# A change to a kernel

A Trainium2 kernel in raw Bass. Each change is traced through the code before it is run; then its result is given, and at the end why.

## The kernel

This version passes the check below. Parts that the changes do not touch are left out, as marked.

~~~python
from contextlib import ExitStack
import concourse.bass as bass
from concourse import mybir
F32 = mybir.dt.float32
F32R = mybir.dt.float32r
BF16 = mybir.dt.bfloat16
I32 = mybir.dt.int32
U32 = mybir.dt.uint32
ALU = mybir.AluOpType
ACT = mybir.ActivationFunctionType
AX = mybir.AxisListType
P = 128
BATCH, TOK, CH = 4, 512, 64
TXT = 77
D = 2 * CH
TT = TOK // P
TILES = TT + 1
T = TOK + TXT
ROWS = [P] * TT + [TXT]
NEG = -1.0e30
DQ = CH // 8
UNITS = 4 * TT
# ... lines 23 to 27 left out
FH, FD = 2, 64
# ... lines 29 to 43 left out
def fusion_kernel(nc, A, out):
    ctx = ExitStack()
    with ctx:
# ... lines 47 to 62 left out
        ident = sb("ident", [P, P])
# ... lines 64 to 69 left out
        hhalf = sb("hhalf", [P, FH])
# ... lines 71 to 75 left out
        qkg = sb("qkg", [P, FH])
# ... lines 77 to 125 left out
        xT = sb1("xT", [P, TOK])
# ... lines 127 to 132 left out
        nmax = sb1("nmax", [P, UNITS])
        psum_e = sb1("psum_e", [P, UNITS])
        rsum = sb1("rsum", [P, UNITS])
# ... lines 136 to 189 left out
        lqbd = sb2("lqbd", [P, 2, 2, P])
        la = sb2("la", [P, 2, LH, P])
        lo = sb2("lo", [P, 2, 4, P])
        lsbd = sb2("lsbd", [P, 2, LH * LV])
        linear_part.close()
        w2_h = sb("w2_h", [P, E * EK, D], F32R)
        w2_l = sb("w2_l", [P, E * EK, D], F32R)
        attention_part = ExitStack()
        def sb3(name, shape, dt=F32):
            return attention_part.enter_context(nc.sbuf_tensor(name, shape, dt))
        BANK_LQ, BANK_LTXT, BANK_LK, BANK_LV = 0, 1, 2, 3
        COL_LK, COL_LQ = P, 2 * P
        TILE_ORDER = [3, 4, 2, 1, 0]
        FU = 2 * FH * TILES
        kv = sb3("kv", [P, 2, TILES, 2 * D])
        sq = sb3("sq", [P, 2, TILES, D])
        ss = sb3("ss", [P, 2, TILES, FH])
        ssr = sb3("ssr", [P, 2, TILES, FH])
        sqT = sb3("sqT", [P, 2, TP])
        ssq = sb3("ssq", [P, 2, TILES, FH])
        rq = sb3("rq", [P, 2, TILES, FH])
        fq = sb3("fq", [P, 2, FH, T])
# ... lines 212 to 218 stand in the diff
        frs = sb3("frs", [P, FU])
        foT = sb3("foT", [P, 2, T])
        attention_part.close()
        hid = sb("hid", [P, 4, TOK])
        hid_h = sb("hid_h", [P, 2, EK, TOK], F32R)
        hid_l = sb("hid_l", [P, 2, EK, TOK], F32R)
        gated = sb("gated", [P, 2, TOK])
        acc = sb("acc", [P, TOK])
        gimg_d = nc.dram_tensor("gimg_d", (E * BATCH * TT, P), F32).ap()
        gtxt_d = nc.dram_tensor("gtxt_d", (E * len(TXT_ROWS), P), F32).ap()
        gimg_rows = gimg_d.rearrange("(e t) p -> e (t p)", e=E)
        gtxt_rows = gtxt_d.rearrange("(e t) p -> e (t p)", e=E)
        ps = ctx.enter_context(nc.psum_tensor("ps", [P, 8, 512], F32))
        psf = ps[:, :, :].rearrange("p b n -> p (b n)")
        def banks(first, width, rows_=P):
            return psf[0:rows_, first * 512:first * 512 + width]
        S = {}
        for n in ("""const_pool x_loaded qk_weights qk_repeated qk_high params txt_ids txt_embed params_later setup_psum setup_done
                  proj_full xT_ready q_ready k_ready va_ready vb_ready
                  score_full max_ready prob_ready probT_full probT_ready batch_done oT_ready out_full out_done
                  wq_loaded wk_loaded wv_loaded wo_loaded w1_loaded w2_loaded
                  tx_stat tx_rstd tx_resid tx_norm tx_normT tx_hT tx_k tx_q tx_v tx_kbd tx_qs tx_vs
                  tx_score tx_shift tx_exp tx_pt tx_pT tx_pv tx_ctx tx_ct tx_cT tx_o
                  tx_f1 tx_g tx_f2 seq_tok
                  block_params l_weights e_loaded e_high e_split l_wT l_wT_done
                  stat_tok stat_h
# ... lines 245 to 251 stand in the diff
        gate_in = [sem(f"gate_in{e}") for e in range(E)]
        AT_NORM1, AT_TURN1, AT_PROJECT = 1, 2, 3
        AT_SCORES = [4, 5, 6, 7]
        AT_TURN = [5, 6, 7, 8]
        AT_VALUES = [6, 7, 8, 9]
        AT_CTX_TURN, AT_OUT, AT_NORM2, AT_TURN2, AT_UP, AT_DOWN = 10, 11, 12, 15, 16, 17
        AT_SPLIT = 14
        BATCHES = UNITS // 4
# ... lines 260 to 267 stand in the diff
        BANK_TX = 4
        BANK_TV, BANK_TQ, BANK_TK = 5, 6, 7
        BANK_TY, BANK_TPT, BANK_TC = 5, 6, 7
        BANKS_UP = [5, 6, 7, 4]
        def unit(n):
            batch, m = divmod(n, 4)
            return 2 * (batch // 2) + m % 2, 2 * (batch % 2) + m // 2
        block = ctx.enter_context(nc.Block())
        def nth(turn, per_turn, k):
            return turn * per_turn + k
        def add_bias(pool, rows_, l):
            pool.tensor_tensor(tx_res[:, :, :], tx[:, :, :],
                               rows_[:, bass.ds(l, 1), :].broadcast_to([TXT, BATCH, D]), ALU.add).then_inc(S["tx_resid"], 1)
        @block.sync
        def _(sp):
            tokw = [("w1", 0, 0), ("w4", 0, 1), ("w7", 1, 2), ("w10", 1, 3)]
            tokk = [("w2", 0, 0), ("w5", 1, 1), ("w8", 1, 2), ("w11", 0, 3)]
            tokv = [("w3", 0, 0), ("w6", 1, 1), ("w9", 1, 2), ("w12", 0, 3)]
            sp.dma_start(x_in[:, :, :], A["x"][0].rearrange("(t p) c s -> p t (c s)", p=P)).then_inc(S["x_loaded"], 16)
            sp.dma_start(tok_idx[:, :], A["x_txt"].rearrange("b s -> s b"), allow_slow_non_contiguous=True).then_inc(S["txt_ids"], 16)
            sp.wait_ge(S["const_pool"], 1)
# ... lines 289 to 343 left out
            for h in range(FH):
                load("l_weights", vrow_f[VEC["qn"]:VEC["qn"] + 1, h * FD:(h + 1) * FD], A["L0_ffn_qn_g"].unsqueeze(0))
                load("l_weights", vrow_f[VEC["kn"]:VEC["kn"] + 1, h * FD:(h + 1) * FD], A["L0_ffn_kn_g"].unsqueeze(0))
# ... lines 347 to 386 left out
        def _(pool):
            pool.memset(w_qk_in[:, :, :, :], 0.0)
            pool.memset(w_tv[:, :], 0.0)
            pool.memset(ident[:, :], 0.0)
            pool.drain().then_inc(S["const_pool"], 1)
            pool.affine_select(out=ident[:, :], in_=ident[:, :], compare_op=ALU.not_equal, fill=1.0,
# ... lines 393 to 477 left out
            deviations(slice(TT, TILES_ALL, TILES), BATCH)
            for s in range(2):
                linear_input(s * TILES + TT).then_inc(S["la_norm_txt"], 1)
            for p in range(PAIRS):
                for i in range(TILES):
                    for s in range(2):
# ... lines 484 to 489 left out
                        r = ROWS[i]
# ... lines 491 to 525 left out
            for p in range(PAIRS):
                ten = lambda buffer: buffer[:, 0:FH * TILES].rearrange("p (t h) -> p t h", h=FH)
# ... lines 528 to 541 left out
                for k in range(EK):
                    part = slice((p * EK + k) * EK, (p * EK + k + 1) * EK)
# ... lines 544 to 547 left out
                for s in range(2):
                    pool.wait_ge(S["y_high"], nth(p, 2, s + 1))
                    for cols in (bass.ds((2 * p + s) * TOK, TOK), bass.ds(BATCH * TOK + (2 * p + s) * TXT, TXT)):
                        op = pool.tensor_tensor(y_l[:, cols], y_all[:, cols], y_h[:, cols].bitcast(F32), ALU.subtract)
                    op.then_inc(S["y_split"], 1)
        @block.tensor
        def _(pe):
            def transpose(dst, src, rows_in):
                return pe.transpose(dst, src, ident[0:rows_in, 0:rows_in])
# ... lines 557 to 560 left out
                mm.then_inc(S["proj_full"], 1)
            def tok_project_qk(b):
                pe.wait_ge(S["xT_ready"], nth(b, 1, 1))
                for k, bank in enumerate((BANK_Q, BANK_K)):
                    pe.matmul(ps[:, bank, :], w_qk[:, k, :, :].rearrange("p a r -> p (a r)"), xT[:, :], start=True, stop=True).then_inc(S["proj_full"], 1)
            def tok_project_v(b):
                for half in range(2):
                    if half == 1:
                        pe.wait_ge(S["out_done"], nth(b, BATCHES, 1))
                    for t in range(2):
                        tile_ = 2 * half + t
                        mm = pe.matmul(ps[:, BANK_V + half, t * 256:(t + 1) * 256], xT[:, tile_ * P:(tile_ + 1) * P],
                                       w_tv[:, :], start=True, stop=True)
                    mm.then_inc(S["proj_full"], 1)
            def tok_scores(b, n):
                a, i = unit(n)
                if n == 0:
                    pe.wait_ge(S["q_ready"], nth(b, 1, 1))
                    pe.wait_ge(S["k_ready"], nth(b, 1, 1))
                if n >= 2:
                    pe.wait_ge(S["prob_ready"], nth(b, UNITS, n - 1))
# ... lines 582 to 593 stand in the diff
            def tok_batch_values(b, k, j):
                if j == 0:
                    pe.wait_ge(S["probT_ready"], nth(b, UNITS, 4 * k + 4))
                    pe.wait_ge(S["out_done"], nth(b, BATCHES, k + 1))
                for h in range(2):
                    a = 2 * (k // 2) + h
                    mm = pe.matmul(ps[h * CH:(h + 1) * CH, BANK_O, 0:2 * P], v_tok[:, j, a * CH:(a + 1) * CH], probT[:, k % 2, h, j, :],
                                   start=(j == 0), stop=(j == TT - 1))
                if j == TT - 1:
                    mm.then_inc(S["batch_done"], 1)
            def tok_turn_back(b, k):
                pe.wait_ge(S["oT_ready"], nth(b, BATCHES, k + 1))
# ... lines 606 to 614 stand in the diff
                    mm = transpose(ps[:, BANK_TX, b * TXT:(b + 1) * TXT], tx_n[:, b, :], TXT)
                mm.then_inc(S["tx_normT"], 1)
            def txt_project(l):
                pe.wait_ge(S["tx_hT"], nth(l, 2, 1))
                pe.wait_ge(S["wk_loaded"], nth(l, 16, 16))
                pe.matmul(ps[:, BANK_TK, 0:SEQ4], w_k[:, :], hT[:, :], start=True, stop=True).then_inc(S["tx_k"], 1)
                pe.wait_ge(S["wq_loaded"], nth(l, 16, 16))
                pe.matmul(ps[:, BANK_TQ, 0:SEQ4], w_q[:, :], hT[:, :], start=True, stop=True).then_inc(S["tx_q"], 1)
                pe.wait_ge(S["wv_loaded"], nth(l, 16, 16))
                for b in range(BATCH):
                    mm = pe.matmul(ps[0:TXT, BANK_TV, b * D:(b + 1) * D], hT[:, b * TXT:(b + 1) * TXT], w_v[:, :], start=True, stop=True)
                mm.then_inc(S["tx_v"], 1)
            def txt_scores(l, b):
                if b == 0:
                    pe.wait_ge(S["tx_qs"], nth(l, 1, 1))
                    pe.wait_ge(S["tx_vs"], nth(l, 1, 1))
                else:
                    pe.wait_ge(S["tx_shift"], nth(l, BATCH, b))
                pe.wait_ge(S["tx_kbd"], nth(l, BATCH, b + 1))
                for g in range(2):
                    pe.matmul(ps[0:TXT, BANK_TX + g, 0:HALF], tqT[:, b * TXT:(b + 1) * TXT],
                              kbd[:, b, g * HALF:(g + 1) * HALF], start=True, stop=False)
# ... lines 637 to 662 left out
                mm.then_inc(S["tx_ct"], 1)
            def txt_out(l):
                pe.wait_ge(S["tx_cT"], nth(l, 1, 1))
                pe.wait_ge(S["wo_loaded"], nth(l, 16, 16))
                for b in range(BATCH):
                    mm = pe.matmul(ps[0:TXT, BANK_TY, b * D:(b + 1) * D], cT[:, b * TXT:(b + 1) * TXT], w_o[:, :], start=True, stop=True)
                mm.then_inc(S["tx_o"], 1)
            def txt_up(l):
                pe.wait_ge(S["tx_hT"], nth(l, 2, 2))
                pe.wait_ge(S["w1_loaded"], nth(l, 16, 16))
                for j in range(KT):
                    pe.matmul(ps[:, BANKS_UP[j], 0:SEQ4], w_1[:, j * P:(j + 1) * P], hT[:, :], start=True, stop=True).then_inc(S["tx_f1"], 1)
            def txt_down(l):
                pe.wait_ge(S["tx_g"], nth(l, KT, KT))
                pe.wait_ge(S["w2_loaded"], nth(l, 16, 16))
                for b in range(BATCH):
                    for j in range(KT):
                        mm = pe.matmul(ps[0:TXT, BANK_TY, b * D:(b + 1) * D], gact[:, j, b * TXT:(b + 1) * TXT],
                                       w_2[:, j, :], start=(j == 0), stop=(j == KT - 1))
                mm.then_inc(S["tx_f2"], 1)
            def first_loop_turn(t, last=False):
                tok_project_v(t)
# ... lines 685 to 691 stand in the diff
                        txt_project(t)
                    if n in AT_VALUES:
                        txt_values(t, AT_VALUES.index(n))
                    if n in AT_SCORES:
                        txt_scores(t, AT_SCORES.index(n))
                    if n in AT_TURN:
                        txt_turn_probs(t, AT_TURN.index(n), 0)
                    if n == AT_CTX_TURN:
                        txt_turn_ctx(t)
                    if n == AT_OUT:
                        txt_out(t)
                    if n == UNITS and not last:
                        tok_turn_x(t + 1)
                    if n == UNITS and last:
                        pe.wait_ge(S["l_weights"], 16 * (4 + 4 + 2 * FH))
                        for k in range(4):
                            mm = transpose(ps[:, BANK_XT, k * P:(k + 1) * P], w_lraw[:, k, :], P)
                        mm.then_inc(S["l_wT"], 1)
                    if n == AT_TURN2:
                        txt_turn_norm(t, 2)
                    if 1 <= n <= UNITS:
                        tok_turn(t, n - 1)
                    if n == UNITS + 1 and not last:
                        tok_project_qk(t + 1)
                    if n == UNITS + 1 and last:
# ... lines 717 to 728 left out
                    if n in AT_BATCH_BACK:
                        tok_turn_back(t, AT_BATCH_BACK.index(n))
                    if n in AT_TURN:
                        txt_turn_probs(t, AT_TURN.index(n), 1)
# ... lines 733 to 753 left out
            def turn_linear(p, s, tiles):
                for i in tiles:
                    r = ROWS[i]
# ... lines 757 to 759 left out
            def turn_tiles(s):
                for i in range(TILES):
                    r = ROWS[i]
# ... lines 763 to 766 left out
            PAIR_ROWS = P // 4
            def la_scores(p, s, i):
                r = ROWS[i]
# ... lines 770 to 772 left out
                for g in range(4):
                    rows_ = slice(g * PAIR_ROWS, (g + 1) * PAIR_ROWS)
                    mm = pe.matmul(ps[0:r, BA + g, 0:2 * r], lk[rows_, s, i * P:i * P + r],
                                   lqbd[rows_, s, :, 0:r], start=True, stop=True)
                mm.then_inc(S["la_at"], 1)
            def la_outputs(p, s, i):
                r = ROWS[i]
                bank = BO + s
                if i >= 1:
                    pe.wait_ge(S["la_sbd"], nth(p, 2 * TT, 2 * (i - 1) + s + 1))
                    pe.wait_ge(S["seq_tile"], nth(p, 2 * TILES, 2 * (i - 1) + s + 1))
                    for g in range(4):
                        pe.matmul(ps[:, bank, g * r:(g + 1) * r], lsbd[:, s, g * P:(g + 1) * P], lq[:, s, i * P:i * P + r],
                                  start=(g == 0), stop=False, skip_group_check=True)
                pe.wait_ge(S["la_masked"], nth(p, 2 * TILES, 2 * i + s + 1))
                for h in range(LH):
                    p0, g = LV * (h % 2), h // 2
                    mm = pe.matmul(ps[p0:p0 + LV, bank, g * r:(g + 1) * r], lv[0:r, s, i, h * LV:(h + 1) * LV],
                                   la[0:r, s, h, 0:r], start=(i == 0 and h < 2), stop=True, skip_group_check=True)
                mm.then_inc(S["la_ot"], 1)
            def la_state(p, s, i):
                if i >= 1:
                    pe.wait_ge(S["la_sbd"], nth(p, 2 * TT, 2 * (i - 1) + s + 1))
                for g in range(4):
                    rows_ = slice(g * PAIR_ROWS, (g + 1) * PAIR_ROWS)
                    mm = pe.matmul(ps[rows_, BS + s, 0:2 * LV], lktok[:, s, i, rows_], lv[:, s, i, 2 * g * LV:2 * (g + 1) * LV],
                                   start=(i == 0), stop=(i == TT - 1), skip_group_check=True)
                mm.then_inc(S["la_state"], 1)
            def la_project(p, s, i):
                r = ROWS[i]
# ... lines 803 to 807 left out
            for p in range(PAIRS):
# ... lines 809 to 840 left out
                def spread(dst, s, i):
                    r = ROWS[i]
# ... lines 843 to 884 left out
                            la_state(p, s, i)
                for s in range(2):
                    la_project(p, s, TT)
            pe.wait_ge(S["lin_free"], BATCH + 2)
            pe.wait_ge(S["block_params"], 16 * (6 + E))
            units = [(i, h, s) for i in TILE_ORDER for h in range(FH) for s in range(2)]
            def fa_scores(p, n):
                i, h, s = units[n]
                r, width = ROWS[i], min((i + 1) * P, T)
                if n >= 2:
                    pe.wait_ge(S["fa_exp"], nth(p, FU, n - 1))
                else:
                    pe.wait_ge(S["fa_qT"], nth(p, 2 * FH, FH * (s + 1)))
                    pe.wait_ge(S["fa_kT"], nth(p, 2, s + 1))
                    pe.wait_ge(S["fa_ssq_sb"], nth(p, 2, s + 1))
                lhsT = fq[:, s, h, i * P:i * P + r]
                for c, w in ((0, min(width, 512)), (512, width - 512)):
                    if w > 0:
                        pe.matmul(ps[0:r, 4 * s + c // 512, 0:w], lhsT, fk[:, s, c:c + w],
                                  start=True, stop=False, skip_group_check=True)
                c0 = 4 * s * 512 + i * P
# ... lines 906 to 912 stand in the diff
                pe.wait_ge(S["fa_pn"], nth(p, FU, n + 1))
                if n >= 2:
                    wait_pT(p, n - 2)
                for j in range(i + 1):
# ... lines 917 to 934 stand in the diff
                    pe.wait_ge(S["y_done"], nth(p, 2, s + 1))
                    pe.wait_ge(S["fa_xn"], nth(p, 2, s + 1))
                    turn_tiles(s).then_inc(S["fa_xT"], 1)
                for s in range(2):
                    pe.wait_ge(S["fa_hT"], nth(p, 2, s + 1))
                    for i in range(TILES):
                        if i >= 2:
                            pe.wait_ge(S["fa_kv_sb"], nth(p, 2 * TILES, s * TILES + i - 1))
                        pe.matmul(ps[:, 4 * s + 2 + i % 2, 0:2 * D], sT[:, s, i * P:(i + 1) * P], w_fqkv[:, D:3 * D],
                                  start=True, stop=True).then_inc(S["fa_kv"], 1)
                    wide(4 * s, w_fqkv[:, 0:D], sT[:, s, :], TP).then_inc(S["fa_q"], 1)
                for s in range(2):
                    pe.wait_ge(S["fa_sqT"], nth(p, 2, s + 1))
                    for i in range(TILES):
                        mm = pe.matmul(ps[:, 4 * s + 1, 2 * P + FH * i:2 * P + FH * (i + 1)], sqT[:, s, i * P:(i + 1) * P], hhalf[:, :],
                                       start=True, stop=True)
                    mm.then_inc(S["fa_ssq"], 1)
                for s in range(2):
                    pe.wait_ge(S["fa_norm"], nth(p, 2, s + 1))
                    for i in range(TILES):
                        r = ROWS[i]
                        c0 = (4 * s + 2) * 512 + i * P
                        mm = transpose(psf[:, c0:c0 + r], kv[0:r, s, i, 0:D], r)
                    mm.then_inc(S["fa_T"], 1)
                for n in range(FU + 3):
                    if n < FU:
# ... lines 961 to 968 stand in the diff
            pe.wait_ge(S["y_done"], BATCH + 2)
            pe.wait_ge(S["e_split"], BATCH)
            for j, r in enumerate([P] * (BATCH * TT) + TXT_ROWS):
                mm = pe.matmul(ps[0:r, 7, j * E:(j + 1) * E], y_all[:, j * P:j * P + r], w_gate[:, :], start=True, stop=True)
            mm.then_inc(S["g_ps"], 1)
            pe.wait_ge(S["y_split"], BATCH)
            pe.wait_ge(S["w2_split"], PAIRS)
            def turn_gates():
                pe.wait_ge(S["g_ready"], 1)
                transpose(ps[:, 6, 0:P], gate_img[:, :, :].rearrange("p e t -> p (e t)"), P)
                transpose(ps[0:E * len(TXT_ROWS), 6, P:2 * P], gate_txt[:, :, :].rearrange("p e t -> p (e t)"), P).then_inc(S["g_turned"], 1)
            def experts(c, rows, cols, first=False):
                width = sum(rows)
                def up(e):
                    for f in range(EK):
                        n = e * EK + f
                        if n >= 4:
                            pe.wait_ge(S["up_done"], nth(c, E * EK, n - 3))
                        for k, (w, y) in enumerate(((w1_h, y_h), (w1_h, y_l), (w1_l, y_h))):
                            mm = pe.matmul(ps[:, n % 4, 0:width], w[:, e, f * P:(f + 1) * P], y[:, cols], start=(k == 0), stop=(k == 2))
                        mm.then_inc(S["up"], 1)
# ... lines 990 to 1012 left out
            experts(0, [P] * TT, slice(0, TOK), first=True)
            with pe.Fori(1, BATCH) as c:
                experts(c, [P] * TT, bass.ds(c * TOK, TOK))
            experts(BATCH, TXT_ROWS, slice(BATCH * TOK, POS))
            turn_back(BATCH, TXT_ROWS)
        @block.vector
        def _(dve):
# ... lines 1020 to 1033 left out
            def tok_max(b, n):
                dve.wait_ge(S["score_full"], nth(b, UNITS, n + 1))
                dve.tensor_reduce(nmax[:, n:n + 1], ps[:, n % 2, :], AX.X, ALU.max, negate=True).then_inc(S["max_ready"], 1)
            def tok_out(b, k):
                s, i0, units_ = k // 2, 2 * (k % 2), slice(4 * k, 4 * k + 4)
                dve.wait_ge(S["prob_ready"], nth(b, UNITS, 4 * k + 4))
# ... lines 1040 to 1106 left out
            def first_loop_turn(t, last=False):
                for n in range(UNITS + 2):
                    if 2 <= n < UNITS:
# ... lines 1110 to 1121 left out
                    if n in AT_VALUES:
                        txt_context(t, AT_VALUES.index(n))
                    if n in AT_SCORES:
                        txt_shift(t, AT_SCORES.index(n))
# ... lines 1126 to 1133 left out
                    if n == UNITS + 1 and not last:
                        tok_queries_keys(t + 1)
                    if n in AT_BATCH_OUT:
                        tok_out(t, AT_BATCH_OUT.index(n))
                    if AT_NORM2 <= n < AT_NORM2 + 2:
                        normalise_part(t, 2, n - AT_NORM2)
                    if n == UNITS + 1:
# ... lines 1141 to 1160 left out
            for part in range(3):
                cols = slice(part * DQ, (part + 1) * DQ)
# ... lines 1163 to 1169 left out
            dve.tensor_reduce(hhalf[:, :], hmask[:, :].rearrange("p (h j) -> p h j", h=FH), AX.X, ALU.add)
# ... lines 1171 to 1197 left out
            def la_cols(text):
                return slice(TOK, T) if text else slice(0, TOK)
# ... lines 1200 to 1242 left out
            def la_mask(p, s, i):
                r = ROWS[i]
# ... lines 1245 to 1254 left out
            def la_residual(p, s, i):
                r = ROWS[i]
# ... lines 1257 to 1320 left out
            for h in range(FH):
                rows_ = slice(h * FD, (h + 1) * FD)
                dve.scalar_tensor_tensor(qkg[rows_, h:h + 1], vcol_f[rows_, VEC["qn"]:VEC["qn"] + 1], FD ** 0.5,
                                         vcol_f[rows_, VEC["kn"]:VEC["kn"] + 1], ALU.mult, ALU.mult)
            dve.drain()
            units = [(i, h, s) for i in TILE_ORDER for h in range(FH) for s in range(2)]
            def rowmax(p, n):
                i, h, s = units[n]
                r, width = ROWS[i], min((i + 1) * P, T)
                dve.wait_ge(S["fa_s"], nth(p, FU, n + 1))
                dve.tensor_reduce(fnm[0:r, n:n + 1], banks(4 * s, width, r), AX.X, ALU.max, negate=True)
                dve.drain()
                if n < 2:
                    dve.wait_ge(S["fa_rq"], nth(p, 2, s + 1))
                dve.tensor_tensor(fnb[0:r, n:n + 1], fnm[0:r, n:n + 1], rq[0:r, s, i, h:h + 1], ALU.mult).then_inc(S["fa_max"], 1)
            def scale(p, n):
                i, h, s = units[n]
                r, width = ROWS[i], min((i + 1) * P, T)
                dve.wait_ge(S["fa_exp"], nth(p, FU, n + 1))
                dve.reciprocal(frs[0:r, n:n + 1], fsum[0:r, n:n + 1])
                dve.drain()
# ... lines 1342 to 1358 stand in the diff
                    dve.tensor_scalar(sT[:, s, 0:T], banks(4 * s, T), vcol_f[:, VEC["fg"]:VEC["fg"] + 1],
                                      vcol_f[:, VEC["fc"]:VEC["fc"] + 1], ALU.mult, ALU.add).then_inc(S["fa_hT"], 1)
                def lengths(s):
                    for i in range(TILES):
                        dve.wait_ge(S["fa_kv_sb"], nth(p, 2 * TILES, s * TILES + i + 1))
                        dve.tensor_tensor(sq[:, s, i, :], kv[:, s, i, 0:D], kv[:, s, i, 0:D], ALU.mult)
                    dve.drain()
                    dve.tensor_reduce(ss[:, s, :, :], sq[:, s, :, :].rearrange("p t (h d) -> p t h d", d=FD), AX.X, ALU.add).then_inc(S["fa_ss"], 1)
                def head_queries(s):
                    dve.wait_ge(S["fa_q"], nth(p, 2, s + 1))
                    for h in range(FH):
                        dve.tensor_scalar(fq[:, s, h, :], banks(4 * s, T), qkg[:, h:h + 1], None, ALU.mult).then_inc(S["fa_qT"], 1)
                for s in range(2):
                    lengths(s)
                    head_queries(s)
                for s in range(2):
                    dve.wait_ge(S["fa_rs"], nth(p, 2, s + 1))
                    k4 = kv[:, s, :, 0:D].rearrange("p t (h d) -> p t h d", d=FD)
                    dve.tensor_tensor(k4, k4, ssr[:, s, :, :].unsqueeze(3).broadcast_to([P, TILES, FH, FD]), ALU.mult).then_inc(S["fa_norm"], 1)
                for s in range(2):
# ... lines 1379 to 1391 stand in the diff
                        op = dve.tensor_copy(y_h[:, cols], y_all[:, cols])
                    op.then_inc(S["y_high"], 1)
            dve.memset(lg[:, :, :], 0.0)
            dve.wait_ge(S["g_ps"], 1)
            dve.drain()
            for rows_, t0, t1 in ((P, 0, GT - 1), (TXT_ROWS[-1], GT - 1, GT)):
                dve.tensor_tensor(lg[0:rows_, t0:t1, :], ps[0:rows_, 7, t0 * E:t1 * E].rearrange("p (t e) -> p t e", e=E),
                                  gb_r[0:rows_, :].unsqueeze(1).broadcast_to([rows_, t1 - t0, E]), ALU.add)
            dve.drain()
            dve.tensor_reduce(lgm[:, :], lg[:, :, :], AX.X, ALU.max, negate=True)
            dve.drain()
            dve.tensor_tensor(lg[:, :, :], lg[:, :, :], lgm[:, :].unsqueeze(2).broadcast_to([P, GT, E]), ALU.add).then_inc(S["g_shift"], 1)
            dve.wait_ge(S["g_exp"], 1)
            dve.tensor_reduce(lgm[:, :], lg[:, :, :], AX.X, ALU.add)
            dve.drain()
            dve.reciprocal(lgm[:, :], lgm[:, :])
            dve.drain()
            for part, t0, t1 in ((gate_img, 0, BATCH * TT), (gate_txt, BATCH * TT, GT)):
                op = dve.tensor_tensor(part[:, :, :].rearrange("p e t -> p t e"), lg[:, t0:t1, :],
                                       lgm[:, t0:t1].unsqueeze(2).broadcast_to([P, t1 - t0, E]), ALU.mult)
            op.then_inc(S["g_ready"], 1)
# ... lines 1413 to 1474 left out
        def _(act):
            def tok_exp(b, n):
                act.wait_ge(S["max_ready"], nth(b, UNITS, n + 1))
                if n >= 2:
                    act.wait_ge(S["probT_full"], nth(b, UNITS, n - 1))
                act.activation(prob[:, n % 2, :], ps[:, n % 2, :], ACT.Exp, bias=nmax[:, n:n + 1],
                               accum_out=psum_e[:, n:n + 1]).then_inc(S["prob_ready"], 1)
            def tok_probT(b, n):
                act.wait_ge(S["probT_full"], nth(b, UNITS, n + 1))
# ... lines 1484 to 1487 left out
                act.activation(probT[:, k % 2, m % 2, :, i * P:(i + 1) * P], ps[:, BANK_T, :].rearrange("p (j t) -> p j t", j=TT),
                               ACT.Copy).then_inc(S["probT_ready"], 1)
            def tok_oT(b, k):
                act.wait_ge(S["batch_done"], nth(b, BATCHES, k + 3))
                act.activation(oT[:, :], ps[:, BANK_O, 0:2 * P], ACT.Copy).then_inc(S["oT_ready"], 1)
# ... lines 1493 to 1495 left out
            def txt_pT(l, b, g):
                act.wait_ge(S["tx_pt"], nth(l, 2 * BATCH, 2 * b + g + 1))
                act.activation(tpT[:, b, g * HALF:(g + 1) * HALF], ps[0:TXT, BANK_TPT, 0:HALF], ACT.Copy).then_inc(S["tx_pT"], 1)
# ... lines 1499 to 1503 left out
            def tok_xT(b):
                act.wait_ge(S["proj_full"], nth(b, 5, 1))
                act.activation(xT[:, :], ps[:, BANK_XT, :], ACT.Copy).then_inc(S["xT_ready"], 1)
            def tok_high(b):
                for k, (high, bank) in enumerate(((q_high, BANK_Q), (k_high, BANK_K))):
                    act.wait_ge(S["proj_full"], nth(b, 5, k + 2))
                    act.activation(high[:, :], ps[:, bank, :], ACT.Copy).then_inc(S["qk_high"], 1)
            def first_loop_turn(t, last=False):
                act.wait_ge(S["proj_full"], nth(t, 5, 4))
                act.activation(v_tok[:, 0:2, :], ps[:, BANK_V, :], ACT.Copy).then_inc(S["va_ready"], 1)
                act.wait_ge(S["proj_full"], nth(t, 5, 5))
                act.activation(v_tok[:, 2:4, :], ps[:, BANK_V + 1, :], ACT.Copy).then_inc(S["vb_ready"], 1)
                for n in range(UNITS + 2):
                    if n < UNITS:
# ... lines 1518 to 1521 left out
                    if n in AT_BATCH_BACK:
                        tok_oT(t, AT_BATCH_BACK.index(n))
                    if n in AT_TURN:
                        txt_pT(t, AT_TURN.index(n), 0)
                    if n == AT_CTX_TURN:
                        act.wait_ge(S["tx_ct"], nth(t, 1, 1))
                        act.activation(cT[:, :], ps[:, BANK_TX, 0:SEQ4], ACT.Copy).then_inc(S["tx_cT"], 1)
                    if n == UNITS and not last:
                        tok_xT(t + 1)
                    if n == UNITS and last:
                        act.wait_ge(S["l_wT"], 1)
                        act.activation(w_lT[:, 0:4 * P], ps[:, BANK_XT, :], ACT.Copy).then_inc(S["l_wT_done"], 1)
                    if 1 <= n <= UNITS:
                        tok_probT(t, n - 1)
                    if n in AT_TURN:
                        txt_pT(t, AT_TURN.index(n), 1)
                    if n in AT_SCORES:
                        txt_exp(t, AT_SCORES.index(n))
                    if n == AT_UP:
                        txt_gelu(t)
                    if n == UNITS + 1 and not last:
                        tok_high(t + 1)
                    if n == UNITS + 1 and last:
                        act.wait_ge(S["l_wT"], 2)
                        act.activation(w_lT[:, 4 * P:6 * P], ps[:, BANK_Q, 0:2 * P], ACT.Copy)
                        act.activation(w_loT[:, 0:2, :], ps[:, BANK_Q, 2 * P:4 * P].rearrange("p (g n) -> p g n", g=2), ACT.Copy).then_inc(S["l_wT_done"], 1)
                        act.wait_ge(S["l_wT"], 3)
                        act.activation(w_loT[:, 2:4, :], ps[:, BANK_XT, 0:2 * P].rearrange("p (g n) -> p g n", g=2), ACT.Copy)
                        act.activation(vcol_f[:, :], ps[:, BANK_XT, 2 * P:2 * P + NVEC[1]], ACT.Copy).then_inc(S["l_wT_done"], 1)
# ... lines 1551 to 1557 left out
            with act.Fori(0, PAIRS) as p:
                for s in range(2):
                    act.wait_ge(S["la_normT"], nth(p, 4, s + 1))
                    act.activation(sT[:, s, 0:TOK], ps[:, 4 * s, :], ACT.Copy).then_inc(S["la_hT"], 1)
                def exps(s, text):
                    cols = slice(TOK, T) if text else slice(0, TOK)
# ... lines 1564 to 1566 left out
                def values(i):
                    for s in range(2):
                        act.wait_ge(S["la_vfull"], nth(p, 2 * TILES, 2 * i + s + 1))
                        act.activation(lv[:, s, i, :], ps[:, 4 * s + BANK_LV, :], ACT.Copy).then_inc(S["la_vdone"], 1)
                def keys(s):
                    act.wait_ge(S["la_ktps"], nth(p, 2, s + 1))
                    act.activation(lktok[:, s, :, :], ps[:, 4 * s + BANK_LK, :].rearrange("p (t d) -> p t d", t=TT), ACT.Copy).then_inc(S["la_ktok"], 1)
                exps(0, 0)
                for s in range(2):
                    act.wait_ge(S["la_normT"], nth(p, 4, s + 3))
                    act.activation(sT[:, s, TOK:T], ps[:, 4 * s + BANK_LTXT, 0:TXT], ACT.Copy).then_inc(S["la_hT"], 1)
# ... lines 1578 to 1580 left out
                exps(0, 1)
                exps(1, 1)
                keys(0)
                values(2)
                keys(1)
                values(3)
                values(4)
                for i in range(TILES):
                    for s in range(2):
                        r = ROWS[i]
                        act.wait_ge(S["la_ot"], nth(p, 2 * TILES, 2 * i + s + 1))
                        act.activation(lo[:, s, :, 0:r], ps[:, s, 0:4 * r].rearrange("p (g t) -> p g t", g=4), ACT.Copy).then_inc(S["la_lo"], 1)
            act.sem_inc(S["y_done"], 2)
            units = [(i, h, s) for i in TILE_ORDER for h in range(FH) for s in range(2)]
            def exp(p, n):
                i, h, s = units[n]
                r, width = ROWS[i], min((i + 1) * P, T)
                act.wait_ge(S["fa_max"], nth(p, FU, n + 1))
                if n >= 2:
                    act.wait_ge(S["fa_pn"], nth(p, FU, n - 1))
                act.activation(fp[0:r, s, 0:width], banks(4 * s, width, r), ACT.Exp, bias=fnb[0:r, n:n + 1], scale=rq[0:r, s, i, h:h + 1],
                               accum_out=fsum[0:r, n:n + 1]).then_inc(S["fa_exp"], 1)
# ... lines 1603 to 1625 stand in the diff
                        act.wait_ge(S["fa_kv"], nth(p, 2 * TILES, s * TILES + i + 1))
                        act.activation(kv[:, s, i, :], ps[:, 4 * s + 2 + i % 2, 0:2 * D], ACT.Copy).then_inc(S["fa_kv_sb"], 1)
                for s in range(2):
                    act.wait_ge(S["fa_qT"], nth(p, 2 * FH, FH * (s + 1)))
                    act.activation(sqT[:, s, :], banks(4 * s, TP), ACT.Square).then_inc(S["fa_sqT"], 1)
                for s in range(2):
                    act.wait_ge(S["fa_T"], nth(p, 2, s + 1))
                    act.activation(fk[:, s, :], banks(4 * s + 2, T), ACT.Copy).then_inc(S["fa_kT"], 1)
# ... lines 1634 to 1640 stand in the diff
                for s in range(2):
                    act.wait_ge(S["y_ps"], nth(p, 2, s + 1))
                    act.activation(y_all[:, bass.ds((2 * p + s) * TOK, TOK)], ps[:, 4 * s, :], ACT.Copy)
                    act.activation(y_all[:, bass.ds(BATCH * TOK + (2 * p + s) * TXT, TXT)], ps[:, 4 * s + 1, 0:TXT], ACT.Copy).then_inc(S["y_done"], 1)
            act.wait_ge(S["g_shift"], 1)
            act.activation(lg[:, :, :], lg[:, :, :], ACT.Exp).then_inc(S["g_exp"], 1)
            def experts(c, width):
                for n in range(E * EK):
                    e, f = divmod(n, EK)
                    act.wait_ge(S["up"], nth(c, E * EK, n + 1))
                    if n >= 4:
                        act.wait_ge(S["hid_split"], nth(c, E * EK, n - 3))
                    if f == 0 and e >= 2:
                        act.wait_ge(S["down"], nth(c, E, e - 1))
                    bias = vcol_f[:, VEC["eb"] + n:VEC["eb"] + n + 1]
                    op = act.activation(hid[:, n % 4, 0:width], ps[:, n % 4, 0:width], ACT.Gelu_apprx_tanh, bias=bias)
                    if f < EK - 1:
                        op = act.activation(hid_h[:, e % 2, f, 0:width], ps[:, n % 4, 0:width], ACT.Gelu_apprx_tanh, bias=bias)
                    op.then_inc(S["up_done"], 1)
            with act.Fori(0, BATCH) as c:
                experts(c, TOK)
            experts(BATCH, BATCH * TXT)
# ... lines 1663 to 1677 left out
~~~

## The check

Each version is built for the chip and then run in the instruction-level simulator with its race detector on. The run must end, and the outputs must be finite and agree with the reference within bounds. A version can fail by a data race, a semaphore race, a deadlock, NaN or inf, wrong values, a read of memory that it has not written, or a refusal by the build. The simulator fills memory that was never written with NaN and refuses most reads of bytes that still belong to an earlier tile. The race detector takes semaphore waits and drains, with what follows from them, as order. Queue order serves between TensorE's matmuls and transposes, except in the row-tile case below; on another engine it does not order a compute instruction's write after an earlier compute instruction's read, whatever the distance. It also counts as data races, when nothing orders them, two engines on one PSUM bank and 32-partition quadrant, reads included; two matmuls from different row tiles of one tiling mode into one bank and quadrant; and two Pool instructions in which different Q7 cores both read or both write the same 16 partitions, the cores being counted from each operand's start partition. A wait on an engine's compute instruction covers its earlier compute instructions. Most reads of SBUF or PSUM bytes last written under another tensor's name are refused, padding included.

## Change 1, to the kernel above

~~~diff
--- before.py
+++ after.py
@@ -212,7 +212,7 @@
         fk = sb3("fk", [P, 2, T])
         fp = sb3("fp", [P, 2, T])
         fpn = sb3("fpn", [P, 2, T])
-        fpT = sb3("fpT", [P, 2, 512])
+        fpT = sb3("fpT", [P, 2, FH, 512])
         fnm = sb3("fnm", [P, FU])
         fnb = sb3("fnb", [P, FU])
         fsum = sb3("fsum", [P, FU])
@@ -245,7 +245,7 @@
                   la_norm la_norm_txt la_normT la_hT la_qk la_min la_exp la_feat la_vfull la_vdone la_qz la_den la_rden la_rT la_q
                   la_ktps la_ktok la_qbd la_at la_masked la_ot la_lo la_state la_sbd la_y seq_tile lin_free
                   fa_xn fa_xT fa_hT fa_kv fa_kv_sb fa_q fa_sqT fa_ssq fa_ssq_sb fa_rq fa_ss fa_rs fa_norm fa_T fa_qT fa_kT fa_s fa_max fa_exp fa_pn
-                  fa_pt fa_pT_act fa_pT_dve fa_o fa_oT y_ps y_done y_high y_split
+                  fa_pt fa_pT_act fa_o fa_oT y_ps y_done y_high y_split
                   g_ps g_shift g_exp g_ready g_turned g_row g_kept txt_moved w2_split
                   up up_done hid_split down acc_used acc_done y_turned chunk_done stored""").split():
             S[n] = sem(n)
@@ -260,8 +260,7 @@
         AT_BATCH_VALUES = [[5, 6, 7, 8], [10, 10, 11, 11], [13, 13, 14, 14], [17, 17, 17, 17]]
         AT_BATCH_BACK = [9, 12, 15]
         AT_BATCH_OUT = [9, 12, 15]
-        BANK_WARM = 6
-        WARM = {1: 2, 2: 1}
+        WARM = {0: 2, 1: 1, 8: 1, 11: 1, 14: 1}
         HALF = HEADS * TXT // 2
         BANK_XT, BANK_Q, BANK_K, BANK_V = 0, 1, 0, 2
         BANK_S, BANK_T, BANK_O = 0, 2, 3
@@ -582,12 +581,14 @@
                 rows_ = slice(32 * a, 32 * a + 3 * DQ)
                 pe.matmul(ps[:, BANK_S + n % 2, :], qT[rows_, i * P:(i + 1) * P], kT[rows_, :], start=True, stop=True).then_inc(S["score_full"], 1)
             def tok_turn(b, n):
-                pe.wait_ge(S["prob_ready"], nth(b, UNITS, n + 1))
                 if n == 0:
                     pe.wait_ge(S["va_ready"], nth(b, 1, 1))
                     pe.wait_ge(S["vb_ready"], nth(b, 1, 1))
                 else:
                     pe.wait_ge(S["probT_ready"], nth(b, UNITS, n))
+                for _ in range(WARM.get(n, 0)):
+                    pe.matmul(ps[:, BANK_T, :], ident[:, :], xT[:, :], start=True, stop=True)
+                pe.wait_ge(S["prob_ready"], nth(b, UNITS, n + 1))
                 for j in range(TT):
                     mm = transpose(ps[:, BANK_T, j * P:(j + 1) * P], prob[:, n % 2, j * P:(j + 1) * P], P)
                 mm.then_inc(S["probT_full"], 1)
@@ -606,9 +607,6 @@
                 for i in range(2):
                     mm = transpose(ps[:, BANK_O, (2 + i) * P:(3 + i) * P], oT[:, i * P:(i + 1) * P], P)
                 mm.then_inc(S["out_full"], 1)
-            def keep_warm(n):
-                for _ in range(WARM.get(n, 0)):
-                    pe.matmul(ps[:, BANK_WARM, :], ident[:, :], xT[:, :], start=True, stop=True)
             def txt_turn_norm(l, k):
                 pe.wait_ge(S["tx_norm"], nth(l, 2, k))
                 for b in range(BATCH):
@@ -685,7 +683,6 @@
                 for n in range(UNITS + 2):
                     if n < UNITS:
                         tok_scores(t, n)
-                    keep_warm(n)
                     if n == AT_TURN1:
                         txt_turn_norm(t, 1)
                     if n == AT_PROJECT:
@@ -906,7 +903,7 @@
                 pe.matmul(psf[0:r, c0:c0 + r], identb[0:r, 0:r], causalb[0:r, 0:r],
                           start=False, stop=True, skip_group_check=True).then_inc(S["fa_s"], 1)
             def wait_pT(p, n):
-                pe.wait_ge(S["fa_pT_act" if n % 2 == 0 else "fa_pT_dve"], nth(p, FU // 2, n // 2 + 1))
+                pe.wait_ge(S["fa_pT_act"], nth(p, FU, n + 1))
             def fa_turn(p, n):
                 i, h, s = units[n]
                 r = ROWS[i]
@@ -917,18 +914,18 @@
                     c = ROWS[j]
                     mm = transpose(ps[0:c, 4 * s + 2, j * r:(j + 1) * r], fpn[0:r, s, j * P:j * P + c], r)
                 mm.then_inc(S["fa_pt"], 1)
-            def fa_values(p, n):
-                i, h, s = units[n]
+            def fa_values(p, k, s):
+                i = TILE_ORDER[k]
                 r = ROWS[i]
-                wait_pT(p, n)
-                k = TILE_ORDER.index(i)
-                if h == 0 and k >= 1:
+                wait_pT(p, 4 * k + 2 + s)
+                if k >= 1:
                     pe.wait_ge(S["fa_oT"], nth(p, 2 * TILES, 2 * (k - 1) + s + 1))
                 for j in range(i + 1):
                     c = ROWS[j]
-                    mm = pe.matmul(ps[:, 4 * s + 3, h * P:h * P + r],
-                                   kv[0:c, s, j, D:2 * D], fpT[0:c, s, j * r:(j + 1) * r],
-                                   start=(j == 0), stop=(j == i))
+                    for h in range(FH):
+                        rows_ = slice(h * FD, (h + 1) * FD)
+                        mm = pe.matmul(ps[rows_, 4 * s + 3, 0:r], kv[0:c, s, j, D + h * FD:D + (h + 1) * FD],
+                                       fpT[0:c, s, h, j * r:(j + 1) * r], start=(j == 0), stop=(j == i), skip_group_check=True)
                 mm.then_inc(S["fa_o"], 1)
             with pe.Fori(0, PAIRS) as p:
                 for s in range(2):
@@ -961,8 +958,8 @@
                         fa_scores(p, n)
                     if 2 <= n <= FU + 1:
                         fa_turn(p, n - 2)
-                    if n >= 3:
-                        fa_values(p, n - 3)
+                    if n >= 5 and (n - 5) % 4 < 2:
+                        fa_values(p, (n - 5) // 4, (n - 5) % 4)
                 for s in range(2):
                     pe.wait_ge(S["fa_oT"], nth(p, 2 * TILES, 2 * TT + s + 1))
                     wide(4 * s, w_fo[:, :], foT[:, s, :]).then_inc(S["y_ps"], 1)
@@ -1342,17 +1339,6 @@
                 if n >= 2:
                     dve.wait_ge(S["fa_pt"], nth(p, FU, n - 1))
                 dve.tensor_scalar(fpn[0:r, s, 0:width], fp[0:r, s, 0:width], frs[0:r, n:n + 1], None, ALU.mult).then_inc(S["fa_pn"], 1)
-            def copy_pT(p, n):
-                i, h, s = units[n]
-                r = ROWS[i]
-                dve.wait_ge(S["fa_pt"], nth(p, FU, n + 1))
-                if n >= 2:
-                    dve.wait_ge(S["fa_o"], nth(p, FU, n - 1))
-                if i < TT:
-                    dve.tensor_copy(fpT[:, s, 0:(i + 1) * r], ps[:, 4 * s + 2, 0:(i + 1) * r]).then_inc(S["fa_pT_dve"], 1)
-                else:
-                    dve.tensor_copy(fpT[:, s, 0:TT * r], ps[:, 4 * s + 2, 0:TT * r])
-                    dve.tensor_copy(fpT[0:r, s, TT * r:(TT + 1) * r], ps[0:r, 4 * s + 2, TT * r:(TT + 1) * r]).then_inc(S["fa_pT_dve"], 1)
             with dve.Fori(0, PAIRS) as p:
                 for s in range(2):
                     dve.wait_ge(S["fa_xT"], nth(p, 2, s + 1))
@@ -1379,13 +1365,11 @@
                     dve.wait_ge(S["fa_ssq"], nth(p, 2, s + 1))
                     dve.tensor_scalar(ssq[:, s, :, :], ps[:, 4 * s + 1, 2 * P:2 * P + FH * TILES].rearrange("p (t h) -> p t h", h=FH),
                                       1e-12, None, ALU.add).then_inc(S["fa_ssq_sb"], 1)
-                for n in range(FU + 2):
+                for n in range(FU + 1):
                     if n < FU:
                         rowmax(p, n)
                     if 1 <= n <= FU:
                         scale(p, n - 1)
-                    if n >= 2 and (n - 2) % 2 == 1:
-                        copy_pT(p, n - 2)
                 for s in range(2):
                     dve.wait_ge(S["y_done"], nth(p, 2, s + 3))
                     for cols in (bass.ds((2 * p + s) * TOK, TOK), bass.ds(BATCH * TOK + (2 * p + s) * TXT, TXT)):
@@ -1603,23 +1587,21 @@
             def copy_pT(p, n):
                 i, h, s = units[n]
                 r = ROWS[i]
+                k = n // 4
                 act.wait_ge(S["fa_pt"], nth(p, FU, n + 1))
-                if n >= 2:
-                    act.wait_ge(S["fa_o"], nth(p, FU, n - 1))
+                if k >= 1:
+                    act.wait_ge(S["fa_o"], nth(p, 2 * TILES, 2 * (k - 1) + s + 1))
                 if i < TT:
-                    act.activation(fpT[:, s, 0:(i + 1) * r], ps[:, 4 * s + 2, 0:(i + 1) * r], ACT.Copy).then_inc(S["fa_pT_act"], 1)
+                    act.activation(fpT[:, s, h, 0:(i + 1) * r], ps[:, 4 * s + 2, 0:(i + 1) * r], ACT.Copy).then_inc(S["fa_pT_act"], 1)
                 else:
-                    act.activation(fpT[:, s, 0:TT * r], ps[:, 4 * s + 2, 0:TT * r], ACT.Copy)
-                    act.activation(fpT[0:r, s, TT * r:(TT + 1) * r], ps[0:r, 4 * s + 2, TT * r:(TT + 1) * r], ACT.Copy).then_inc(S["fa_pT_act"], 1)
+                    act.activation(fpT[:, s, h, 0:TT * r], ps[:, 4 * s + 2, 0:TT * r], ACT.Copy)
+                    act.activation(fpT[0:r, s, h, TT * r:(TT + 1) * r], ps[0:r, 4 * s + 2, TT * r:(TT + 1) * r], ACT.Copy).then_inc(S["fa_pT_act"], 1)
             def copy_oT(p, n):
                 i, h, s = units[n]
                 if h == FH - 1:
                     r = ROWS[i]
-                    act.wait_ge(S["fa_o"], nth(p, FU, n + 1))
-                    for k in range(FH):
-                        rows_ = slice(k * FD, (k + 1) * FD)
-                        op = act.activation(foT[rows_, s, i * P:i * P + r], ps[rows_, 4 * s + 3, k * P:k * P + r], ACT.Copy)
-                    op.then_inc(S["fa_oT"], 1)
+                    act.wait_ge(S["fa_o"], nth(p, 2 * TILES, 2 * (n // 4) + s + 1))
+                    act.activation(foT[:, s, i * P:i * P + r], ps[:, 4 * s + 3, 0:r], ACT.Copy).then_inc(S["fa_oT"], 1)
             with act.Fori(0, PAIRS) as p:
                 for s in range(2):
                     for i in range(TILES):
@@ -1634,7 +1616,7 @@
                 for n in range(FU + 4):
                     if n < FU:
                         exp(p, n)
-                    if 2 <= n < FU + 2 and (n - 2) % 2 == 0:
+                    if 2 <= n < FU + 2:
                         copy_pT(p, n - 2)
                     if n >= 4:
                         copy_oT(p, n - 4)
~~~

### Trace

1. The diff, in order.
 - `fpT` becomes `[P, 2, FH, 512]`: 8192 bytes a partition instead of 4096.
 - Semaphore `fa_pT_dve` is dropped.
 - `BANK_WARM` goes; `WARM` is now keyed by the `n` of `tok_turn`.
 - `tok_turn`: the `prob_ready` wait moves below new warm matmuls into `BANK_T` (2), which read `ident` and `xT`.
 - `keep_warm` and its call are removed.
 - `wait_pT` counts `fa_pT_act` per unit, `nth(p, FU, n + 1)`.
 - `fa_values(p, k, s)` writes bank `4*s+3` in two partition halves; `fa_o` now counts 10 a turn.
 - The PE loop calls it for `n >= 5 and (n - 5) % 4 < 2`.
 - DVE `copy_pT` goes and its loop shrinks to `FU + 1`.
 - ACT `copy_pT` runs for all 20 units, with a new `fa_o` wait.
 - `copy_oT` becomes one activation over 128 partitions.

2. Space. The attention part grows by 4096 bytes. It closes before `hid` is allocated, so the peak is the larger of the two. Many sizes are left out, so no total can be formed. The shifted tensors overlay other bytes of closed earlier parts. PE waits `lin_free` before starting, and the printed ACT and DVE writes follow `fa_*` increments from PE.

3. Does a warm matmul overwrite bank 2 while it is in use? `BANK_T` is also `BANK_V`. For n = 0 the matmul sits after `va_ready`, which ACT raises on its copy out of `ps[:, BANK_V, :]`. For n = 1, 8, 11, 14 it sits after `probT_ready` at `nth(b, UNITS, n)`, raised by the ACT copy of unit n-1 out of `BANK_T`. No printed reader remains. The transposes for unit n follow on the same queue and cover all 512 columns (4 of 128). Both use all 128 rows, so one row tile is involved, and each overwrites. Closed.

4. Could `xT` be rewritten under a warm read? The last warm is in `tok_turn(t, 14)`, issued in loop trip n = 15. `tok_turn_x(t + 1)` comes at n = 16, and `tok_xT` waits `proj_full` at `nth(b, 5, 1)`, the first increment of that batch. An increment on a PE matmul or transpose covers earlier PE matmuls and transposes, as matmuls complete in program order by the Trainium skill's TensorE page. Before the first read, `tok_project_qk` has waited `xT_ready`. Moving `prob_ready` down leaves it ahead of the transposes that read `prob`. Closed.

5. Units are `n = 4k + 2h + s`. PE calls: n = 5 gives (0,0), n = 6 gives (0,1), n = 9 gives (1,0), n = 21 gives (4,0), n = 22 gives (4,1). The range stops at 22, so all ten calls happen. `wait_pT(p, 4 * k + 2 + s)` asks for counts 3, 4, 7, ..., 19, 20. ACT raises the count once per unit in order, so count 3 covers units 0 and 2, both heads of s = 0; count 4 covers units 1 and 3. Each call has both heads' data.

6. Is there a cycle? `copy_pT(4)` on ACT (trip 6) waits `fa_pt` 5 and `fa_o` 1. PE raises `fa_o` 1 at n = 5 and `fa_pt` 5 at n = 6. The n = 5 call waits `fa_pT_act` 3, from `copy_pT(2)` in ACT trip 4, behind `exp(4)`; that needs `fa_s` 5 from PE n = 4 and `fa_pn` 3. `copy_pT(5)` (trip 7) needs `fa_o` 2 from PE n = 6, where `fa_values(0,1)` waits count 4 from `copy_pT(3)`, ACT trip 5. `exp(6)` needs `fa_pn` 5; `scale(4)` needs `fa_exp` 5 and `fa_pt` 3, both earlier. PE n = 9 waits count 7 (ACT trip 8, needing `fa_turn(6)` at PE n = 8) and `fa_oT` 1 from `copy_oT(2)`, ACT trip 6, which needs `fa_o` 1. At the end, `copy_pT(19)` in trip 21 needs `fa_turn(19)` at PE n = 21, ahead of the n = 22 wait for count 20; `copy_oT(19)` in trip 23 needs `fa_o` 10. Every wait points backwards.

7. Can ACT overwrite `fpT` before PE has read it? For unit 6 (k = 1, h = 1, s = 0) the wait is `fa_o` 2*0+0+1 = 1, from `fa_values(0,0)`, whose increment follows all its matmuls on both heads. For k = 0 there is no wait; in the next p the previous reader is `fa_values(4, s)`. `copy_oT(18)` and `copy_oT(19)` waited `fa_o` 9 and 10 on the same ACT queue in the previous turn, so the order is carried by waits. Closed.

8. Bank `4*s+2`: `fa_turn(n)` calls `wait_pT(p, n - 2)`, so unit 6 waits count 5, i.e. `copy_pT(4)`, the last reader of that s. DVE no longer reads this bank. At the next p, the `fa_kv` matmuls come after PE has waited count 20. Closed.

9. Bank `4*s+3`: for k ≥ 1 PE waits `fa_oT` `2*(k-1)+s+1`; `copy_oT` raises it at units 4k+2 and 4k+3, in s order, so count 3 is (k=1, s=0). For k = 0 the earlier user is the `fa_T` transpose output read into `fk`, behind `fa_kT`, which `fa_scores` waits for at n = 0 and 1. Ten increments a turn fit the unchanged final wait `2 * TT + s + 1` (9, 10).

10. The two heads interleave open groups in one bank. Does one `start` clear the other's bits? Outputs are partitions 0–63 and 64–127. The Trainium skill's PSUM page states that a first matmul clears bits over the bank times the quadrants written, and that groups in different quadrants are independent. Head 0 touches quadrants 0–1, head 1 quadrants 2–3. K is 128, or 77 for j = 4, both starting at partition 0 and needing the full row tile. The groups stay independent.

11. Values. `lhsT` is `[c, 64]`, `rhs` `[c, r]`, output `[64, r]`. `kv` columns `D + h*FD` onward are head h's values. The old path computed all 128 output rows per head and kept rows h from columns `h*P`; the new one writes those rows directly, so `foT` matches. For i = 4, r = 77: columns 0–307 are written on 128 partitions and 308–384 on 77, and the j = 4 read is `fpT[0:77]`. For i = 3 all 512 columns are written. No unwritten byte is read.

12. Removed DVE waits: `fa_pt` and `fa_o`. The remaining `scale` keeps `fa_pt` at `n - 1`, guarding `fpn`; its last trip is n = 20 with unit 19. DVE then waits `y_done`, downstream of every attention matmul. No printed line still uses `fa_pT_dve`.

13. The riskiest new access is ACT's refilling of `fpT[:, s, h]`, closed by `act.wait_ge(S["fa_o"], nth(p, 2 * TILES, 2 * (k - 1) + s + 1))` and, across turns, by the wait in `copy_oT`. The unformed space total is the remaining doubt. The forecast is that the version passes.

Verdict before the run: it passes the check (chance of passing: 88 in 100).

### Result

The version passed the check. It also gave the right result on a Trainium2 chip.

## Why change 1 passed

A near version failed with a data race:

~~~text
PsumBankConflict: PSUM bank conflict (core 0): Activation READ(ps) and the earlier PE WRITE(ps) both use PSUM bank 6, partitions 0-31, and nothing orders them: the earlier instruction is PE instruction #147 and engine Activation is only synchronized with PE instructions through #145.
Prior Instruction I-886 :  PE Matmult out=[dt.float32@ps_set+3072:[[4096, 128], [1, 512]]] in=[dt.float32@xT_set:[[512, 128], [1, 512]], dt.float32@ident_set:[[128, 128], [1, 128]]] start_tensor_calc=True stop_tensor_calc=True tile_size=(128, 128) tile_position=(0, 0) 
[cut]
~~~

From that version to this one:

~~~diff
--- before.py
+++ after.py
@@ -261,6 +261,5 @@
         AT_BATCH_BACK = [9, 12, 15]
         AT_BATCH_OUT = [9, 12, 15]
-        BANK_WARM = 6
-        WARM = {1: 2, 2: 1, 9: 1, 12: 1, 15: 1}
+        WARM = {0: 2, 1: 1, 8: 1, 11: 1, 14: 1}
         HALF = HEADS * TXT // 2
         BANK_XT, BANK_Q, BANK_K, BANK_V = 0, 1, 0, 2
@@ -583,5 +582,4 @@
                 pe.matmul(ps[:, BANK_S + n % 2, :], qT[rows_, i * P:(i + 1) * P], kT[rows_, :], start=True, stop=True).then_inc(S["score_full"], 1)
             def tok_turn(b, n):
-                pe.wait_ge(S["prob_ready"], nth(b, UNITS, n + 1))
                 if n == 0:
                     pe.wait_ge(S["va_ready"], nth(b, 1, 1))
@@ -589,4 +587,7 @@
                 else:
                     pe.wait_ge(S["probT_ready"], nth(b, UNITS, n))
+                for _ in range(WARM.get(n, 0)):
+                    pe.matmul(ps[:, BANK_T, :], ident[:, :], xT[:, :], start=True, stop=True)
+                pe.wait_ge(S["prob_ready"], nth(b, UNITS, n + 1))
                 for j in range(TT):
                     mm = transpose(ps[:, BANK_T, j * P:(j + 1) * P], prob[:, n % 2, j * P:(j + 1) * P], P)
@@ -607,7 +608,4 @@
                     mm = transpose(ps[:, BANK_O, (2 + i) * P:(3 + i) * P], oT[:, i * P:(i + 1) * P], P)
                 mm.then_inc(S["out_full"], 1)
-            def keep_warm(n):
-                for _ in range(WARM.get(n, 0)):
-                    pe.matmul(ps[:, BANK_WARM, :], ident[:, :], xT[:, :], start=True, stop=True)
             def txt_turn_norm(l, k):
                 pe.wait_ge(S["tx_norm"], nth(l, 2, k))
@@ -686,5 +684,4 @@
                     if n < UNITS:
                         tok_scores(t, n)
-                    keep_warm(n)
                     if n == AT_TURN1:
                         txt_turn_norm(t, 1)
~~~

The warm matmuls are the riskiest part. They now write `ps[:, BANK_T, :]`, which is bank 2 and which ACT copies out of. They stand after `pe.wait_ge(S["probT_ready"], nth(b, UNITS, n))`, or after `va_ready` for `n == 0`. ACT raises those counts on its copies out of that bank, so the previous reader has finished. The transposes that refill the bank follow on the same PE queue.

The near version shows what this prevents. Its `keep_warm` wrote `BANK_WARM = 6` at trips 1, 2, 9, 12 and 15 with no wait of its own. Bank 6 is also `BANK_TPT`, from which ACT reads in `txt_pT`, last at trip 8. The message names a PE matmul of `ident` and `xT` at `ps_set+3072`, which is 6 × 512, against an ACT read of bank 6. The PE write is #147, while ACT is synchronized only through #145. Likely pair: the trip 9 warm matmul and the last `txt_pT` copy; the cut message does not name the read.

The deciding rule is the check's: two engines on one bank and quadrant need an order. The PSUM page supports it with a measured collision error. The near version was not run on a chip.

The attention rewrite holds through the `fa_o` and `fa_oT` counts.

The trace in hindsight. The forecast was right. Step 3 decided it: the warm writes follow ACT's release of bank 2. Steps 6, 7 and 9 close the rewritten attention path. Recounted: 20 units, ten `fa_values` calls at trips 5 to 22, waits 3, 4, 7 up to 19, 20, and final `fa_o` counts 9 and 10.

Step 2 left the space total open because sizes are not printed; the build and run settle that. Step 4 leaned on the body of `tok_turn_x`, and step 3 on the left-out neighbours of the ACT copy. The passing run shows no conflict there, and the chip run gave the right result. The trace did not examine bank 6, which this version no longer uses for warm matmuls.

To carry over. When filler matmuls are added or moved to keep TensorE busy, list every engine that reads the bank they write, and find the wait before each filler that covers the bank's last reader.
